# A change to a kernel

A Trainium2 kernel in raw Bass for eight cores. Each change is traced through the code before it is run; then its result is given, and at the end why.

## The inputs

From the reference program:

~~~python
kernel_name = 'mk_recurrent_d1_jaxref_2048_06e6ce'
~~~

The reference program's inputs, by name, type and shape, before any split over the cores:

~~~text
L0_attn_x: float32 [4, 4096, 2048]
L0_attn_Wq: float32 [2048, 2048]
L0_attn_Wk: float32 [2048, 2048]
L0_attn_Wv: float32 [2048, 2048]
L0_attn_Wo: float32 [2048, 2048]
L0_ffn_shared_w1: float32 [2, 2048, 1408]
L0_ffn_shared_b1: float32 [2, 1408]
L0_ffn_shared_w2: float32 [2, 1408, 2048]
L0_ffn_shared_b2: float32 [2, 2048]
L0_ffn_routed_w1: float32 [16, 2048, 1408]
L0_ffn_routed_b1: float32 [16, 1408]
L0_ffn_routed_w2: float32 [16, 1408, 2048]
L0_ffn_routed_b2: float32 [16, 2048]
L0_ffn_centroids: float32 [16, 2048]
L0_ffn_bias: float32 [16]
~~~

## The kernel

This version passes the check below. Parts that the changes do not touch are left out, as marked.

~~~python
import numpy as np
import ml_dtypes
from contextlib import ExitStack
import concourse.bass as bass
import concourse.mybir as mybir
from concourse.bass_utils import run_bass_kernel_spmd
F32 = mybir.dt.float32
BF16 = mybir.dt.bfloat16
I32 = mybir.dt.int32
AF = mybir.ActivationFunctionType
ALU = mybir.AluOpType
AX = mybir.AxisListType
D = 2048
# ... lines 14 to 17 left out
NT = 16
NTA = 20
H = 16
# ... lines 21 to 41 left out
    def sem(self, name):
        if name not in self.h:
            self.h[name] = self.ctx.enter_context(self.nc.semaphore(name))
            self.c[name] = 0
        return self.h[name]
    def inc(self, name, instr, k):
        instr.then_inc(self.sem(name), k)
        self.c[name] += k
# ... lines 50 to 53 left out
def build_program():
# ... lines 55 to 57 left out
    wqk = nc.dram_tensor("wqk", [2 * H * 128, DC * 128], F32, kind="ExternalInput").ap()
# ... lines 59 to 76 left out
    qt_d = nc.dram_tensor("qt_d", [NT * 128, H * 128], BF16, kind="Internal").ap()
    kt_d = nc.dram_tensor("kt_d", [NTA * 128, H * 128], BF16, kind="Internal").ap()
# ... lines 79 to 88 left out
    L = Ledger(nc, gctx)
# ... lines 90 to 92 left out
    stats = gctx.enter_context(nc.sbuf_tensor("stats", [128, NTA, 2], F32))
# ... lines 94 to 175 left out
    with ExitStack() as p1:
# ... lines 177 to 234 left out
        def _(v):
            prol(v)
            def normalise(tt):
                v.wait_ge(L.sem("p1_sd"), tt + 1)
                v.reciprocal(out=stats[:, tt, 1:2], in_=sdb[tt % 2][:])
                v.tensor_copy(out=stats[:, tt, 0:1], in_=mv[tt % 2][:, 0:1])
                v.drain()
# ... lines 242 to 246 left out
                i = v.tensor_scalar(out=xn32[tt % 3][:], in0=xb[tt % 3][:],
                                    scalar1=stats[:, tt, 0:1], scalar2=stats[:, tt, 1:2],
                                    op0=ALU.subtract, op1=ALU.mult)
                L.inc("p1_xn", i, 1)
            for tt in range(NTA):
# ... lines 252 to 254 left out
                v.drain()
# ... lines 256 to 261 left out
            v.drain()
# ... lines 263 to 296 left out
    with ExitStack() as p2:
# ... lines 298 to 304 left out
        units = [(hp, g, part) for part in range(2) for hp in range(H // 2)
                 for g in range(4 + part)]
        NPR = H
        pair_of = [part * (H // 2) + hp for hp, g, part in units]
        last_of = [max(u for u in range(len(units)) if pair_of[u] == k) for k in range(NPR)]
        @block.sync
        def _(sy):
# ... lines 312 to 316 left out
            for u, (hp, g, part) in enumerate(units):
                sy.wait_ge(L.sem("p2_rt"), u + 1)
                dst = kt_d if part else qt_d
                for x in range(2):
                    for k in range(2):
                        to = bass.AP(dst.tensor,
                                     (g * 512 + x * 64) * (H * 128) + (2 * hp + k) * 128,
                                     [[H * 128, 64], [128 * H * 128, 4], [1, 128]])
# ... lines 325 to 353 left out
        def _(v):
            prol(v)
            v.wait_ge(L.sem("p2_tb"), 32)
            for u, (hp, g, part) in enumerate(units):
# ... lines 358 to 360 left out
                for x, tt in ((0, tE), (1, tO)):
                    v.wait_ge(L.sem("p2_mm"), 2 * u + x + 1)
                    v.scalar_tensor_tensor(out=tt[0][:], in0=psq[u % 3][x][:], scalar=scale,
                                           in1=cs, op0=ALU.mult, op1=ALU.mult)
                    i = v.scalar_tensor_tensor(out=tt[1][:], in0=psq[u % 3][x][:], scalar=scale,
                                               in1=sn, op0=ALU.mult, op1=ALU.mult)
                L.inc("p2_ev", i, 1)
                v.drain()
# ... lines 369 to 372 left out
                i = v.tensor_tensor(out=rot[u % 3][1][:], in0=tE[1][:], in1=tO[0][:], op=ALU.add)
                L.inc("p2_rt", i, 1)
                v.drain()
        barrier(["p2_tb", "p2_mm", "p2_ev", "p2_rt", "p2_qw0", "p2_qw1", "p2_qw2"])
    with pv as pr:
# ... lines 378 to 420 left out
        def _(v):
            prol(v)
            v.tensor_tensor(out=sc[:], in0=sgr[:], in1=bc(bplane[:], [[0, NT], [1, 16]]),
                            op=ALU.add)
            v.drain()
            for r in range(KR):
                src = sc if r == 0 else cur[(r - 1) % 2]
                v.reduce_max(out=mr[:, r, :], in_=src[:], axis=AX.X)
                v.drain()
                v.tensor_tensor(out=eq[:], in0=src[:], in1=bc(mr[:, r, :], [[1, NT], [0, 16]]),
                                op=ALU.is_equal)
                v.drain()
                v.tensor_tensor(out=cand[:], in0=eq[:], in1=rev_b, op=ALU.mult)
                v.drain()
                v.reduce_max(out=mi[:], in_=cand[:], axis=AX.X)
                v.drain()
                v.tensor_tensor(out=oh[r][:], in0=cand[:], in1=bc(mi[:], [[1, NT], [0, 16]]),
                                op=ALU.is_equal)
                v.drain()
                if r < KR - 1:
                    v.scalar_tensor_tensor(out=cur[r % 2][:], in0=oh[r][:], scalar=-3e38,
                                           in1=src[:], op0=ALU.mult, op1=ALU.add)
                    v.drain()
            v.tensor_tensor(out=mk0[:], in0=oh[0][:], in1=oh[1][:], op=ALU.add)
            v.tensor_tensor(out=mk1[:], in0=oh[2][:], in1=oh[3][:], op=ALU.add)
            v.drain()
            i = v.tensor_tensor(out=mkb[:], in0=mk0[:], in1=mk1[:], op=ALU.add)
            L.inc("r_mk", i, 1)
            v.tensor_tensor(out=mkf[:], in0=mk0[:], in1=mk1[:], op=ALU.add)
            v.tensor_tensor(out=ms[0][:], in0=mr[:, 0, :], in1=mr[:, 1, :], op=ALU.add)
            v.drain()
            v.tensor_tensor(out=ms[1][:], in0=ms[0][:], in1=mr[:, 2, :], op=ALU.add)
            v.drain()
            v.tensor_tensor(out=ms[0][:], in0=ms[1][:], in1=mr[:, 3, :], op=ALU.add)
            v.drain()
            v.tensor_single_scalar(out=ms[1][:], in_=ms[0][:], scalar=1e-8, op=ALU.max)
            v.drain()
            v.reciprocal(out=rec[:], in_=ms[1][:])
            v.drain()
            v.tensor_tensor(out=gate[:], in0=mr[:], in1=bc(rec[:], [[0, KR], [1, NT]]),
                            op=ALU.mult)
            v.tensor_tensor(out=tmp3[:], in0=sc[:], in1=mkf[:], op=ALU.mult)
            v.drain()
            i = v.tensor_tensor(out=gm[:], in0=tmp3[:], in1=bc(rec[:], [[1, NT], [0, 16]]),
                                op=ALU.mult)
# ... lines 466 to 469 left out
            v.drain()
            for t_ in range(1, NT):
                v.tensor_tensor(out=off[:, t_, :], in0=off[:, t_ - 1, :],
                                in1=tot_s[:, t_ - 1, :], op=ALU.add)
                v.drain()
            v.tensor_tensor(out=nex[:], in0=off[:, NT - 1, :], in1=tot_s[:, NT - 1, :],
                            op=ALU.add)
            v.drain()
            v.tensor_tensor(out=bcmp[:], in0=bc(nex[:], [[1, 16], [0, NK]]), in1=kio_b,
                            op=ALU.is_gt)
            v.drain()
            v.reduce_sum(out=blk[:], in_=bcmp[:], axis=AX.X)
            v.drain()
            v.tensor_copy(out=cum[0][:], in_=blk[:])
            v.drain()
            for k in range(4):
                st = 1 << k
                a, b = cum[k % 2], cum[(k + 1) % 2]
                v.tensor_tensor(out=b[:, st:], in0=a[:, st:], in1=a[:, :16 - st], op=ALU.add)
                v.tensor_copy(out=b[:, :st], in_=a[:, :st])
                v.drain()
            v.tensor_tensor(out=base[:], in0=cum[0][:], in1=blk[:], op=ALU.subtract)
            v.tensor_tensor(out=slot[:], in0=pspre[:], in1=off[:], op=ALU.add)
            v.tensor_tensor(out=ecmp[:], in0=bc(cum[0][:], [[0, NBK], [1, 16]]), in1=bio_b,
                            op=ALU.is_le)
            v.drain()
            v.scalar_tensor_tensor(out=tmp3[:], in0=bc(base[:], [[0, NT], [1, 16]]),
                                   scalar=float(BT), in1=slot[:], op0=ALU.mult, op1=ALU.add)
            v.reduce_sum(out=eb[:], in_=ecmp[:], axis=AX.X)
            v.drain()
            for r in range(KR):
                v.tensor_tensor(out=oh[r][:], in0=oh[r][:], in1=tmp3[:], op=ALU.mult)
            v.drain()
            for r in range(KR):
                v.reduce_sum(out=slf[:, r, :], in_=oh[r][:], axis=AX.X)
            v.drain()
# ... lines 506 to 508 left out
            v.drain()
# ... lines 510 to 512 left out
            v.tensor_scalar(out=bidf[:], in0=widf[:], scalar1=128.0, scalar2=pcol,
                            op0=ALU.mult, op1=ALU.add)
            v.drain()
            v.memset(chg[:, NA:NA + 1], 1.0)
            v.drain()
            i = v.tensor_copy(out=bidx[:], in_=bidf[:])
            L.inc("r_bi", i, 1)
            v.scalar_tensor_tensor(out=eb[:], in0=chg[:], scalar=-SKIP, in1=bidf[:],
                                   op0=ALU.mult, op1=ALU.add)
            v.drain()
            v.tensor_single_scalar(out=widf[:], in_=eb[:], scalar=SKIP, op=ALU.add)
            v.drain()
            i = v.tensor_copy(out=widx[:], in_=widf[:])
            L.inc("r_wi", i, 1)
        def prefix_counts(t):
            t.wait_ge(L.sem("r_mk"), 1)
            i = t.matmul(pspre[:].rearrange("p t e -> p (t e)"), upb[:],
                         mkb[:].rearrange("p t e -> p (t e)"), start=True, stop=True)
            L.inc("r_pre", i, 1)
            i = t.matmul(pstot[:].rearrange("p t e -> p (t e)"), ones2[:],
                         mkb[:].rearrange("p t e -> p (t e)"), start=True, stop=True)
            L.inc("r_pre", i, 1)
        def gates_T(t, q4):
            if q4 == 0:
                t.wait_ge(L.sem("r_gm"), 1)
            for k in range(4):
                i = t.transpose(out=psgt[:, k * 128:(k + 1) * 128],
                                in_=gm[:, q4 * 4 + k, :], identity=iden32[:])
            L.inc("r_gt", i, 1)
        @block.tensor
        def _(t):
            prol(t)
            for gv in range(4 * NTA):
                do, tt = divmod(gv, NTA)
                if tt == 0:
                    t.wait_ge(L.sem(f"v_wd{do % 2}"), 32 * (do // 2 + 1))
                if gv == 12:
                    prefix_counts(t)
                if gv in (16, 20, 24, 28):
                    if gv > 16:
                        t.wait_ge(L.sem("r_gte"), (gv - 16) // 4)
                    gates_T(t, (gv - 16) // 4)
                if gv >= 3:
                    t.wait_ge(L.sem("v_ev"), gv - 2)
                for dc in range(DC):
                    i = t.matmul(psv[gv % 3][:], xnT_sl(tt, dc), wvb[do % 2][:, dc, :],
                                 start=(dc == 0), stop=(dc == DC - 1))
                L.inc("v_mm", i, 1)
        @block.scalar
        def _(s):
            prol(s)
            for gv in range(4 * NTA):
                if gv in (17, 21, 25, 29):
                    q4 = (gv - 17) // 4
                    s.wait_ge(L.sem("r_gt"), q4 + 1)
                    i = s.copy(out=GTb[0:16, q4 * 512:(q4 + 1) * 512], in_=psgt[:])
                    L.inc("r_gte", i, 1)
                s.wait_ge(L.sem("v_mm"), gv + 1)
                if gv >= 4:
                    s.wait_ge(L.sem(f"v_st{gv % 4}"), 16 * (gv // 4))
                i = s.copy(out=vstg[gv % 4][:], in_=psv[gv % 3][:])
                L.inc("v_ev", i, 1)
        @block.gpsimd
        def _(g):
            prol(g)
            g.memset(zerf[:], 0.0)
            i = g.memset(zer[:], 0)
            L.inc("r_z", i, 1)
            g.wait_ge(L.sem("r_z"), 1)
            i = g.dma_start(out=inv_d.rearrange("(p c) o -> p (c o)", p=128), in_=zer[:])
            L.inc("r_zd", i, 16)
            i = g.dma_start(out=sg_d.rearrange("(p c) o -> p (c o)", p=128), in_=zerf[:])
            L.inc("r_zd", i, 16)
            g.wait_ge(L.sem("r_zd"), 32)
            g.wait_ge(L.sem("r_sl"), 1)
            for r in range(KR):
                for t_ in range(NT):
                    i = g.indirect_dma_start(
                        out=inv_d,
                        out_offset=bass.IndirectOffsetOnAxis(ap=slot_i[:, r, t_:t_ + 1], axis=0),
                        in_=tokid[:, t_:t_ + 1], in_offset=None)
                    L.inc("r_sct", i, 16)
            g.wait_ge(L.sem("v_mm"), NTA)
            load_wv(g, 2)
            g.wait_ge(L.sem("v_mm"), 2 * NTA)
            load_wv(g, 3)
# ... lines 599 to 611 stand in the diff
                L.inc(f"v_st{gv % 4}", i, 16)
            sy.wait_ge(L.sem("r_gte"), 4)
            i = sy.dma_start(out=gtb_d, in_=GTb[:])
            L.inc("r_gtd", i, 16)
            sy.wait_ge(L.sem("r_sct"), L.n("r_sct"))
            with nc.allow_non_contiguous_dma(reason="one token number per row"):
                i = sy.dma_start(out=inv_s[:],
                                 in_=inv_d.rearrange("(c p) o -> p (c o)", p=128))
            L.inc("r_inv", i, 16)
        barrier(["r_inv", "r_wi", "r_gtd", "v_st0", "v_st1",
                 "v_st2", "v_st3", "v_xt"])
    sC.close()
    sB.close()
    sA.close()
    sW = ExitStack()
    w1A = [sW.enter_context(nc.sbuf_tensor(f"w1A_{g}", [128, DC, 128 * (hi - lo)], BF16))
           for g, (lo, hi) in enumerate(W1G)]
    with ExitStack() as p4:
        def buf(name, shape, dt):
            return p4.enter_context(nc.sbuf_tensor(name, shape, dt))
        wo_s = buf("wo_s", [128, H, D], BF16)
        masks = buf("masks", [128, 25, 128], BF16)
        kts = [buf(f"kts{i}", [128, H * 128], BF16) for i in range(6)]
        vs = [buf(f"vs{i}", [128, D], BF16) for i in range(6)]
        qts = [buf(f"qts{i}", [128, H * 128], BF16) for i in range(2)]
        sst = [buf(f"sst{i}", [128, 512], BF16) for i in range(3)]
        aoT = [buf(f"aoT{i}", [128, H, 128], BF16) for i in range(2)]
        pa = [buf(f"pa{i}", [128, 640], BF16) for i in range(2)]
        pan = [buf(f"pan{i}", [128, 640], BF16) for i in range(2)]
        ptb = [buf(f"ptb{i}", [128, 640], BF16) for i in range(2)]
        negm = [buf(f"negm{i}", [128, 1], F32) for i in range(2)]
        smx = [buf(f"smx{i}", [128, 1], F32) for i in range(2)]
        rcx = [buf(f"rcx{i}", [128, 1], F32) for i in range(2)]
        pss = [p4.enter_context(nc.psum_tensor(f"pss{i}", [128, 1024], F32)) for i in range(2)]
        pspt = [p4.enter_context(nc.psum_tensor(f"pspt{i}", [128, 1024], BF16)) for i in range(2)]
        psao = p4.enter_context(nc.psum_tensor("psao", [128, 512], F32))
        psw = p4.enter_context(nc.psum_tensor("psw", [128, 512], F32))
        NU = NT * H
        WLAG = 20
        @block.sync
        def _(sy):
            prol(sy)
            def load_q(qt):
                if qt >= 2:
# ... lines 656 to 668 stand in the diff
                i = sy.dma_start(out=s_d[qt * 128:(qt + 1) * 128, do * 512:(do + 1) * 512],
# ... lines 670 to 683 stand in the diff
                if w >= 0 and w % 4 == 3 and w < NU:
                    store(w // 4)
        @block.gpsimd
        def _(g_):
# ... lines 688 to 701 stand in the diff
                    in_offset=bass.IndirectOffsetOnAxis(ap=bidx[:, k:k + 1], axis=0))
                L.inc("r_b1", i, 16)
            for r in range(KR):
                for t_ in range(NT):
                    i = g_.indirect_dma_start(
                        out=sg_d,
                        out_offset=bass.IndirectOffsetOnAxis(ap=slot_i[:, r, t_:t_ + 1], axis=0),
                        in_=gate[:, r, t_:t_ + 1], in_offset=None)
                    L.inc("r_sgs", i, 16)
            g_.wait_ge(L.sem("r_sgs"), L.n("r_sgs"))
            with nc.allow_non_contiguous_dma(reason="one gate per row"):
                i = g_.dma_start(out=gate_s[:], in_=sg_d.rearrange("(c p) o -> p (c o)", p=128))
            L.inc("r_sgl", i, 16)
        def ntb_v(n):
            return (n + 2) // 3
        def ntb_a(n):
            return n - ntb_v(n)
        @block.tensor
        def _(t):
            prol(t)
            def scores(u):
# ... lines 723 to 729 stand in the diff
                for d in range(5):
                    t.matmul(pss[u % 2][:, d * 128:(d + 1) * 128],
                             qts[qt % 2][:, h * 128:(h + 1) * 128],
                             kts[(qt + d) % 6][:, h * 128:(h + 1) * 128],
                             start=(d == 0 or d == 4), stop=False)
                dlist = range(5) if qt < 4 else (0, 4)
                tc = min(qt, 4)
                for d in dlist:
                    last_b0 = (d == max(x for x in dlist if x < 4))
                    i = t.matmul(pss[u % 2][:, d * 128:(d + 1) * 128], idenb[:],
                                 masks[:, tc * 5 + d, :],
                                 start=False, stop=(last_b0 or d == 4))
                L.inc("a_smm", i, 1)
            def transposes(j):
                t.wait_ge(L.sem("a_pan"), j + 1)
                if j >= 2:
                    t.wait_ge(L.sem("a_pte"), ntb_a(j - 1))
                    t.wait_ge(L.sem("a_ptv"), ntb_v(j - 1))
                for d in range(5):
                    i = t.transpose(out=pspt[j % 2][:, d * 128:(d + 1) * 128],
                                    in_=pan[j % 2][:, d * 128:(d + 1) * 128],
                                    identity=idenb[:])
                L.inc("a_tmm", i, 1)
            def values(j):
# ... lines 754 to 759 stand in the diff
                    i = t.matmul(psao[:, 0:128], vs[(qt + d) % 6][:, h * 128:(h + 1) * 128],
                                 ptb[j % 2][:, d * 128:(d + 1) * 128],
                                 start=(d == 0), stop=(d == 4))
                L.inc("a_avm", i, 1)
            def project(w):
                qt, i16 = divmod(w, 16)
                do, q4 = divmod(i16, 4)
                if w == 0:
                    t.wait_ge(L.sem("a_wo"), L.n("a_wo"))
                if i16 == 0:
                    t.wait_ge(L.sem("a_aoe"), H * (qt + 1))
                if q4 == 0 and w >= 4:
                    t.wait_ge(L.sem("a_sev"), w // 4)
                for h2 in range(4 * q4, 4 * q4 + 4):
                    i = t.matmul(psw[:], aoT[qt % 2][:, h2, :], wo_s[:, h2, do * 512:(do + 1) * 512],
                                 start=(h2 == 0), stop=(h2 == H - 1))
                L.inc("a_wmm", i, 1)
            t.wait_ge(L.sem("a_mk"), 16)
            for u in range(NU + WLAG):
                if u < NU:
                    scores(u)
                if 0 <= u - 2 < NU:
                    transposes(u - 2)
                if u >= WLAG:
                    project(u - WLAG)
                if 0 <= u - 3 < NU:
                    values(u - 3)
        @block.vector
        def _(v):
            prol(v)
            for u in range(NU + WLAG):
                if u < NU:
                    v.wait_ge(L.sem("a_smm"), u + 1)
                    i = v.reduce_max(out=negm[u % 2][:], in_=pss[u % 2][:, 0:640],
                                     axis=AX.X, negate=True)
                    L.inc("a_mx", i, 1)
                j = u - 2
                if 0 <= j < NU and j % 3 == 0:
                    v.wait_ge(L.sem("a_tmm"), j + 1)
                    if j >= 2:
                        v.wait_ge(L.sem("a_avm"), j - 1)
                    i = v.tensor_copy(out=ptb[j % 2][:], in_=pspt[j % 2][:, 0:640])
                    L.inc("a_ptv", i, 1)
                j = u - 1
                if 0 <= j < NU:
                    v.wait_ge(L.sem("a_ex"), j + 1)
                    v.reciprocal(out=rcx[j % 2][:], in_=smx[j % 2][:])
                    v.drain()
                    if j >= 2:
                        v.wait_ge(L.sem("a_tmm"), j - 1)
                    i = v.tensor_single_scalar(out=pan[j % 2][:], in_=pa[j % 2][:],
                                               scalar=rcx[j % 2][:, 0:1], op=ALU.mult)
                    L.inc("a_pan", i, 1)
                w = u - WLAG
                if w >= 0 and w % 4 == 3:
                    e = w // 4
                    v.wait_ge(L.sem("a_wmm"), w + 1)
                    if e >= 3:
                        v.wait_ge(L.sem(f"a_st{e % 3}"), 16 * (e // 3))
                    i = v.tensor_copy(out=sst[e % 3][:], in_=psw[:])
                    L.inc("a_sev", i, 1)
        @block.scalar
        def _(s):
            prol(s)
            for u in range(NU + WLAG):
                j = u - 4
                if 0 <= j < NU:
                    qt, h = divmod(j, H)
                    s.wait_ge(L.sem("a_avm"), j + 1)
                    if h == 0 and qt >= 2:
                        s.wait_ge(L.sem("a_wmm"), 16 * (qt - 1))
                    i = s.copy(out=aoT[qt % 2][:, h, :], in_=psao[:, 0:128])
                    L.inc("a_aoe", i, 1)
                j = u - 2
                if 0 <= j < NU and j % 3:
                    s.wait_ge(L.sem("a_tmm"), j + 1)
                    if j >= 2:
                        s.wait_ge(L.sem("a_avm"), j - 1)
                    i = s.copy(out=ptb[j % 2][:], in_=pspt[j % 2][:, 0:640])
                    L.inc("a_pte", i, 1)
# ... lines 840 to 853 left out
    with ExitStack() as p5:
# ... lines 855 to 868 left out
        def _(g_):
# ... lines 870 to 872 left out
            def load_x(n):
                if n >= 2:
                    g_.wait_ge(L.sem("p5_tr"), 2 * (n - 1))
                b = seq[n][1]
                i = g_.indirect_dma_start(
                    out=xg[n % 2][:], out_offset=None, in_=xnr_d,
                    in_offset=bass.IndirectOffsetOnAxis(ap=inv_s[:, b:b + 1], axis=0))
                L.inc(f"p5_xg{n % 2}", i, 16)
# ... lines 881 to 898 left out
            load_x(0)
            for n in range(NBK):
# ... lines 901 to 903 left out
                if n + 1 < NBK:
                    load_x(n + 1)
# ... lines 906 to 973 left out
        def _(v):
# ... lines 975 to 981 left out
            for n in range(NBK):
# ... lines 983 to 985 left out
                for do in range(4):
# ... lines 987 to 991 left out
                    i = v.tensor_single_scalar(
                        out=ystg[do // 2][:, do % 2 * 512:(do % 2 + 1) * 512],
                        in_=psy[gy % 3][:], scalar=gate_s[:, b:b + 1], op=ALU.mult)
# ... lines 995 to 1007 left out
    NM = 16
    NACC = 6
    order = []
    for m in range(NM):
# ... lines 1012 to 1015 left out
    with ExitStack() as p6:
# ... lines 1017 to 1020 left out
        acc = [buf(f"acc{i}", [128, D], F32) for i in range(NACC)]
        x6 = [buf(f"x6_{i}", [128, D], F32) for i in range(2)]
# ... lines 1023 to 1029 left out
        def stored(z):
            p = z // NT
            return 16 * len([y for y in range(p * NT, z + 1) if y % NACC == z % NACC])
        def gathers(z):
            return 16 * sum(3 if y < NT else 1 for y in range(z + 1) if y % NACC == z % NACC)
        def freed(eng, z):
            if z >= NACC:
                name = "f_as" if z - NACC < NT else "f_ow"
                eng.wait_ge(L.sem(f"{name}{z % NACC}"), stored(z - NACC))
        @block.gpsimd
        def _(g_):
            prol(g_)
            def gather(z, r):
                q = z % NACC
                if r == 0:
                    freed(g_, z)
                elif r < 3:
                    g_.wait_ge(L.sem(f"f_yg{q}"), gathers(z) - 16 * (3 - r))
                else:
                    g_.wait_ge(L.sem(f"f_al{q}"),
                               16 * len([y for y in range(NT, z + 1) if y % NACC == q]))
                i_ = z % NT
                i = g_.indirect_dma_start(
                    out=acc[q][:], out_offset=None, in_=y_d,
                    in_offset=bass.IndirectOffsetOnAxis(ap=slot_i[:, r, i_:i_ + 1], axis=0),
                    compute_op=ALU.bypass if r == 0 else ALU.add)
                L.inc(f"f_yg{q}", i, 16)
            i = g_.dma_start(out=b2b[:], in_=b2h)
            L.inc("f_b2", i, 16)
            for m in range(NT // 2 + 1):
                for mm, r in ((m, 0), (m - 1, 2), (m, 1)):
                    if 0 <= mm < NT // 2:
                        gather(2 * mm, r)
                        gather(2 * mm + 1, r)
            for g in range(4):
                g_.wait_ge(L.sem("f_hmm"), FCN * 7 + W1G[g][1])
                i = g_.dma_start(out=w1A[g][:].rearrange("p dc f -> p (dc f)"),
                                 in_=w1t[g][128:256, :])
                L.inc(f"w1A{g}", i, 16)
            for do in range(4):
                g_.wait_ge(L.sem("f_ymm"), 8 * 7 + 2 * (do + 1))
                i = g_.dma_start(out=w2A[do][:].rearrange("p fc d -> p (fc d)"),
                                 in_=w2t[do][128:256, :])
                L.inc(f"w2A{do}", i, 16)
            for z in range(NT, 2 * NT):
                gather(z, 3)
        @block.tensor
        def _(t):
            prol(t)
            def first(m):
                p = m // 8
                t.wait_ge(L.sem(f"f_xt{m % 2}"), 16 * (m // 2 + 1))
                for g, (lo, hi) in enumerate(W1G):
                    t.wait_ge(L.sem(f"w1A{g}"), 16 * (nA + 1 + p))
                    for fc in range(lo, hi):
                        gh = m * FCN + fc
                        if gh >= 4:
                            t.wait_ge(L.sem("f_hev"), gh - 3)
                        for dc in range(DC):
                            i = t.matmul(psf[gh % 4][:, :256],
                                         w1A[g][:, dc, (fc - lo) * 128:(fc - lo + 1) * 128],
                                         xt[m % 2][:, dc, :], start=(dc == 0), stop=(dc == DC - 1))
                        L.inc("f_hmm", i, 1)
            def second(m):
                p, j = divmod(m, 8)
                t.wait_ge(L.sem("f_hev"), FCN * (m + 1))
                if m == 0:
                    t.wait_ge(L.sem("f_b2"), 16)
                    t.wait_ge(L.sem("f_gt"), 16)
                for do in range(4):
                    t.wait_ge(L.sem(f"w2A{do}"), 16 * (nA + 1 + p))
                    for hf in range(2):
                        gy = 8 * m + 2 * do + hf
                        if gy >= 4:
                            t.wait_ge(L.sem("f_yev"), gy - 3)
                        for fc in range(FCN):
                            i = t.matmul(psz[gy % 4][:], hS[m % 2][:, fc, hf * 128:(hf + 1) * 128],
                                         w2A[do][:, fc, :], start=(fc == 0),
                                         stop=(fc == FCN - 1 and p == 1))
                        if p == 0:
                            tok0 = j * 256 + hf * 128
                            i = t.matmul(psz[gy % 4][:], gtb[:, tok0:tok0 + 128],
                                         b2b[:, do * 512:(do + 1) * 512],
                                         start=False, stop=True)
                        L.inc("f_ymm", i, 1)
            for what, m in order:
                if what == "F":
                    first(m)
                else:
                    second(m)
        @block.scalar
        def _(s):
# ... lines 1122 to 1128 stand in the diff
            s.wait_ge(L.sem("f_nm"), 1)
            todo = []
            for what, m in order:
                if what == "S":
                    if m >= NM // 2:
                        todo += [2 * m, 2 * m + 1]
                    continue
                if m >= 2:
                    s.wait_ge(L.sem("f_ymm"), 8 * (m - 1))
                for fc in range(FCN):
                    if fc in (2, 4, 6, 8) and todo:
                        silu(todo.pop(0))
                    gh = m * FCN + fc
                    s.wait_ge(L.sem("f_hmm"), gh + 1)
                    i = s.activation(out=hS[m % 2][:, fc, :], in_=psf[gh % 4][:, :256],
                                     func=AF.Relu, bias=b1s[:, m // 8, fc:fc + 1])
                    L.inc("f_hev", i, 1)
            for z in todo:
                silu(z)
        @block.vector
        def _(v):
            prol(v)
            i = v.scalar_tensor_tensor(out=nmr[:], in0=stats[:, 4:, 0], scalar=-1.0,
                                       in1=stats[:, 4:, 1], op0=ALU.mult, op1=ALU.mult)
            L.inc("f_nm", i, 1)
            def finish(z):
                a, i_ = acc[z % NACC], z - NT
                v.wait_ge(L.sem("f_si"), i_ + 1)
# ... lines 1157 to 1174 stand in the diff
                    for hf in range(2):
                        gy = 8 * m + 2 * do + hf
                        v.wait_ge(L.sem("f_ymm"), gy + 1)
                        a = acc[(2 * m + hf) % NACC][:, do * 512:(do + 1) * 512]
                        i = v.tensor_tensor(out=a, in0=psz[gy % 4][:], in1=a, op=ALU.add)
                        L.inc("f_yev", i, 1)
            todo = []
            for what, m in order:
                if what == "F":
                    for z in todo:
                        finish(z)
                    todo = []
                    prepare(2 * m)
                    prepare(2 * m + 1)
# ... lines 1189 to 1194 stand in the diff
        @block.sync
        def _(sy):
            prol(sy)
            def rows(i_):
                return slice(i_ * 128, (i_ + 1) * 128)
            def load_xt(m):
                if m >= NM:
                    return
                if m >= 2:
                    sy.wait_ge(L.sem("f_hmm"), FCN * (m - 1))
                j = m % 8
                i = sy.dma_start(out=xt[m % 2][:].rearrange("p dc t -> p (dc t)"),
# ... lines 1207 to 1215 stand in the diff
            def load_s(i_):
                if i_ >= 2:
                    sy.wait_ge(L.sem("f_fin"), i_ - 1)
                i = sy.dma_start(out=s6[i_ % 2][:], in_=s_d[rows(i_), :])
                L.inc(f"f_s{i_ % 2}", i, 16)
            def store_acc(z):
                sy.wait_ge(L.sem("f_yev"), 8 * (z // 2 + 1))
                i = sy.dma_start(out=acc_d[rows(z), :], in_=acc[z % NACC][:])
                L.inc(f"f_as{z % NACC}", i, 16)
            def load_acc(z):
                freed(sy, z)
                sy.wait_ge(L.sem(f"f_as{(z - NT) % NACC}"), stored(z - NT))
                i = sy.dma_start(out=acc[z % NACC][:], in_=acc_d[rows(z - NT), :])
                L.inc(f"f_al{z % NACC}", i, 16)
            def store_out(z):
                sy.wait_ge(L.sem("f_fin"), z - NT + 1)
                i = sy.dma_start(out=outh[rows(z - NT), :], in_=acc[z % NACC][:])
                L.inc(f"f_ow{z % NACC}", i, 16)
            def finished(z):
                store_out(z)
                if z + 2 < 2 * NT:
                    load_x(z + 2)
                    load_s(z + 2 - NT)
            load_xt(0)
# ... lines 1240 to 1247 stand in the diff
                    for z in todo:
                        finished(z)
                    for z in todo:
# ... lines 1251 to 1259 stand in the diff
                        store_acc(z)
                        if z + NACC >= NT:
                            load_acc(z + NACC)
                    if m == NM // 2 - 1:
                        load_s(0)
                        load_s(1)
                else:
                    todo += [2 * m, 2 * m + 1]
            for z in todo:
                finished(z)
            for q in range(NACC):
                sy.wait_ge(L.sem(f"f_ow{q}"), L.n(f"f_ow{q}"))
    sW.close()
    sF.close()
    gctx.close()
    return nc
def _host_constants(hf):
    P0 = hf * 2048
    pos = np.maximum(P0 - HALO + np.arange(TK), 0).astype(np.float64)
    inv = 10000.0 ** (-(np.arange(0, DH, 2, dtype=np.float64)) / DH)
    ang = pos[None, :] * inv[:, None]
    c = np.cos(ang)
    sn = np.sin(ang)
    cosf = np.empty((128, TK), np.float32)
    sinf = np.empty((128, TK), np.float32)
    cosf[:64], cosf[64:] = c, c
    sinf[:64], sinf[64:] = sn, sn
    ii = np.arange(128)[:, None]
    jj = np.arange(128)[None, :]
    masks = np.zeros((128, 25, 128), np.float32)
    for tc in range(5):
        for d in range(5):
            m = np.zeros((128, 128), np.float32)
            if d == 0:
                m[~(jj > ii) * np.ones((128, 128), bool)] = 0.0
                m = np.where(jj > ii, 0.0, -1e9).astype(np.float32)
            elif d == 4:
                m = np.where(jj <= ii, 0.0, -1e9).astype(np.float32)
            if hf == 0 and tc < 4 and tc + d <= 3:
                m[:] = -1e9
            masks[:, tc * 5 + d, :] = m
    masksb = masks.reshape(128, 25 * 128)
    return cosf, sinf, masksb
def _expert_tables(w1, w2, b1):
    a1 = w1.reshape(NE, DC, 128, FF).transpose(0, 2, 1, 3)
    w1t = [np.ascontiguousarray(a1[:, :, :, lo * 128:hi * 128]).reshape(WROWS, -1)
           for lo, hi in W1G]
    a2 = w2.reshape(NE, FCN, 128, D).transpose(0, 2, 1, 3)
    w2t = [np.ascontiguousarray(a2[:, :, :, do * 512:(do + 1) * 512]).reshape(WROWS, -1)
           for do in range(4)]
    b1t = np.ascontiguousarray(b1.reshape(NE, FCN, 128).transpose(0, 2, 1)).reshape(WROWS, FCN)
    return w1t, w2t, b1t
def _route_constants():
    p = np.arange(128)
    upper = (p[:, None] < p[None, :]).astype(np.float32)
    rconst = np.zeros((128, 16 + NK + NBK + 1), np.float32)
    rconst[:, 0:16] = 16 - np.arange(16)
    rconst[:, 16:16 + NK] = BT * np.arange(NK)
    rconst[:, 16 + NK:16 + NK + NBK] = np.arange(NBK)
    rconst[:, 16 + NK + NBK] = 2 * 128 + p
    tokid = (p[:, None] + 128 * np.arange(NT)[None, :]).astype(np.int32)
    return upper, rconst, tokid
def prep_inputs(L0_attn_x, L0_attn_Wq, L0_attn_Wk, L0_attn_Wv, L0_attn_Wo,
                L0_ffn_shared_w1, L0_ffn_shared_b1, L0_ffn_shared_w2, L0_ffn_shared_b2,
                L0_ffn_routed_w1, L0_ffn_routed_b1, L0_ffn_routed_w2, L0_ffn_routed_b2,
                L0_ffn_centroids, L0_ffn_bias):
    x = np.ascontiguousarray(np.asarray(L0_attn_x, dtype=np.float32))
    wqk = np.concatenate([np.asarray(L0_attn_Wq, np.float32), np.asarray(L0_attn_Wk, np.float32)])
    wqk = wqk.reshape(H, 2, 64, 2, D).transpose(0, 3, 1, 2, 4)
    wqk = np.ascontiguousarray(wqk.reshape(2 * H, 128, DC, 128).transpose(0, 3, 2, 1)
                               .reshape(2 * H * 128, DC * 128))
    wvT = np.ascontiguousarray(np.asarray(L0_attn_Wv, np.float32).T)
    woT = np.ascontiguousarray(np.asarray(L0_attn_Wo, np.float32).T)
    w1 = np.concatenate([np.asarray(L0_ffn_shared_w1, np.float32),
                         np.asarray(L0_ffn_routed_w1, np.float32)], 0)
    w2 = np.concatenate([np.asarray(L0_ffn_shared_w2, np.float32),
                         np.asarray(L0_ffn_routed_w2, np.float32)], 0)
    b1 = np.concatenate([np.asarray(L0_ffn_shared_b1, np.float32),
                         np.asarray(L0_ffn_routed_b1, np.float32)], 0)
    w1t, w2t, b1t = _expert_tables(w1, w2, b1)
# ... lines 1340 to 1373 left out
~~~

## The check

Each version is built for the chip and then run in the instruction-level simulator with its race detector on. The run must end, and the outputs must be finite and agree with the reference within bounds. A version can fail by a data race, a semaphore race, a deadlock, NaN or inf, wrong values, a read of memory that it has not written, or a refusal by the build. The simulator fills memory that was never written with NaN and refuses most reads of bytes that still belong to an earlier tile.

## Change 1, to the kernel above

~~~diff
--- before.py
+++ after.py
@@ -599,13 +599,15 @@
         @block.sync
         def _(sy):
             prol(sy)
-            for j in range(NT // 2):
+            def store_xt(j):
                 i = sy.dma_start(
                     out=xnT_d[j * 128:(j + 1) * 128, :].rearrange("p (dc t) -> p dc t", dc=DC),
                     in_=xnT[:, :, j * 256:(j + 1) * 256])
                 L.inc("v_xt", i, 16)
             for gv in range(4 * NTA):
                 do, tt = divmod(gv, NTA)
+                if gv % 6 == 5 and 3 <= gv // 6 < 3 + NT // 2:
+                    store_xt(gv // 6 - 3)
                 sy.wait_ge(L.sem("v_ev"), gv + 1)
                 i = sy.dma_start(out=v_d[tt * 128:(tt + 1) * 128, do * 512:(do + 1) * 512],
                                  in_=vstg[gv % 4][:])
@@ -656,13 +658,16 @@
                     sy.wait_ge(L.sem("a_smm"), H * (qt - 1))
                 i = sy.dma_start(out=qts[qt % 2][:], in_=qt_d[qt * 128:(qt + 1) * 128, :])
                 L.inc(f"a_q{qt % 2}", i, 16)
-            def load_kv(kt):
+            def load_k(kt):
+                if kt >= 6:
+                    sy.wait_ge(L.sem("a_smm"), H * (kt - 5))
+                i = sy.dma_start(out=kts[kt % 6][:], in_=kt_d[kt * 128:(kt + 1) * 128, :])
+                L.inc(f"a_k{kt % 6}", i, 16)
+            def load_v(kt):
                 if kt >= 6:
                     sy.wait_ge(L.sem("a_avm"), H * (kt - 5))
-                i = sy.dma_start(out=kts[kt % 6][:], in_=kt_d[kt * 128:(kt + 1) * 128, :])
-                L.inc(f"a_kv{kt % 6}", i, 16)
                 i = sy.dma_start(out=vs[kt % 6][:], in_=v_d[kt * 128:(kt + 1) * 128, :])
-                L.inc(f"a_kv{kt % 6}", i, 16)
+                L.inc(f"a_v{kt % 6}", i, 16)
             def store(e):
                 qt, do = divmod(e, 4)
                 sy.wait_ge(L.sem("a_sev"), e + 1)
@@ -670,14 +675,19 @@
                                  in_=sst[e % 3][:])
                 L.inc(f"a_st{e % 3}", i, 16)
             load_q(0)
-            for kt in range(6):
-                load_kv(kt)
+            for kt in range(5):
+                load_k(kt)
+            for kt in range(5):
+                load_v(kt)
+            load_k(5)
             load_q(1)
+            load_v(5)
             for u in range(NU + WLAG + 4):
                 qt, i16 = divmod(u, 16)
                 if i16 == 4 and 1 <= qt < NT:
                     if qt + 5 < NTA:
-                        load_kv(qt + 5)
+                        load_k(qt + 5)
+                        load_v(qt + 5)
                     if qt + 1 < NT:
                         load_q(qt + 1)
                 w = u - WLAG - 2
@@ -688,14 +698,17 @@
             prol(g_)
             i = g_.dma_start(out=masks[:].rearrange("p a t -> p (a t)"), in_=maskh)
             L.inc("a_mk", i, 16)
+            g_.wait_ge(L.sem("a_smm"), 1)
             for h in range(H):
                 i = g_.dma_start(out=wo_s[:, h, :], in_=woT[h * 128:(h + 1) * 128, :])
                 L.inc("a_wo", i, 16)
+            g_.wait_ge(L.sem("a_smm"), 4 * H)
             for g in range(4):
                 i = g_.indirect_dma_start(
                     out=w1A[g][:].rearrange("p dc f -> p (dc f)"), out_offset=None, in_=w1t[g],
                     in_offset=bass.IndirectOffsetOnAxis(ap=widx[:, 0:1], axis=0))
                 L.inc(f"w1A{g}", i, 16)
+            g_.wait_ge(L.sem("a_smm"), 6 * H)
             for k in range(NBK):
                 i = g_.indirect_dma_start(
                     out=b1r[:, k, :], out_offset=None, in_=b1t,
@@ -723,7 +736,7 @@
                 qt, h = divmod(u, H)
                 if h == 0:
                     for kt in range(qt, qt + 5):
-                        t.wait_ge(L.sem(f"a_kv{kt % 6}"), 32 * (kt // 6 + 1))
+                        t.wait_ge(L.sem(f"a_k{kt % 6}"), 16 * (kt // 6 + 1))
                     t.wait_ge(L.sem(f"a_q{qt % 2}"), 16 * (qt // 2 + 1))
                 if u >= 2:
                     t.wait_ge(L.sem("a_ex"), u - 1)
@@ -754,6 +767,9 @@
                 qt, h = divmod(j, H)
                 t.wait_ge(L.sem("a_pte"), ntb_a(j + 1))
                 t.wait_ge(L.sem("a_ptv"), ntb_v(j + 1))
+                if h == 0:
+                    for kt in range(qt, qt + 5):
+                        t.wait_ge(L.sem(f"a_v{kt % 6}"), 16 * (kt // 6 + 1))
                 if j >= 1:
                     t.wait_ge(L.sem("a_aoe"), j)
                 for d in range(5):
@@ -1122,7 +1138,7 @@
             prol(s)
             def silu(z):
                 q = z % NACC
-                s.wait_ge(L.sem("f_yev"), 8 * (z // 2 + 1))
+                s.wait_ge(L.sem("f_xu"), z - NT + 1)
                 i = s.activation(out=acc[q][:], in_=acc[q][:], func=AF.Silu,
                                  bias=nmr[:, z - NT:z - NT + 1])
                 L.inc("f_si", i, 1)
@@ -1157,18 +1173,16 @@
                 v.wait_ge(L.sem(f"f_s{i_ % 2}"), 16 * (i_ // 2 + 1))
                 v.tensor_tensor(out=a[:], in0=a[:], in1=s6[i_ % 2][:], op=ALU.mult)
                 v.drain()
-                v.wait_ge(L.sem(f"f_x{z % 2}"), 16 * (z // 2 + 1))
                 i = v.tensor_tensor(out=a[:], in0=a[:], in1=x6[z % 2][:], op=ALU.add)
                 L.inc("f_fin", i, 1)
             def prepare(z):
                 v.wait_ge(L.sem(f"f_yg{z % NACC}"), gathers(z))
-                if z < NT:
-                    v.wait_ge(L.sem(f"f_x{z % 2}"), 16 * (z // 2 + 1))
-                    i = v.scalar_tensor_tensor(out=acc[z % NACC][:], in0=x6[z % 2][:],
-                                               scalar=stats[:, z + 4, 1:2],
-                                               in1=acc[z % NACC][:],
-                                               op0=ALU.mult, op1=ALU.add)
-                    L.inc("f_xu", i, 1)
+            def add_x(z):
+                v.wait_ge(L.sem(f"f_x{z % 2}"), 16 * ((z - NT) // 2 + 1))
+                i = v.scalar_tensor_tensor(out=acc[z % NACC][:], in0=x6[z % 2][:],
+                                           scalar=stats[:, z - NT + 4, 1:2],
+                                           in1=acc[z % NACC][:], op0=ALU.mult, op1=ALU.add)
+                L.inc("f_xu", i, 1)
             def add_products(m):
                 v.drain()
                 for do in range(4):
@@ -1189,6 +1203,9 @@
                 else:
                     add_products(m)
                     if m >= NM // 2:
+                        v.drain()
+                        add_x(2 * m)
+                        add_x(2 * m + 1)
                         todo += [2 * m, 2 * m + 1]
             for z in todo:
                 finish(z)
@@ -1207,9 +1224,7 @@
                                  in_=xnT_d[j * 128:(j + 1) * 128, :])
                 L.inc(f"f_xt{m % 2}", i, 16)
             def load_x(z):
-                if 2 <= z < NT + 2:
-                    sy.wait_ge(L.sem("f_xu"), z - 1)
-                elif z >= NT + 2:
+                if z >= NT + 2:
                     sy.wait_ge(L.sem("f_fin"), z - NT - 1)
                 i = sy.dma_start(out=x6[z % 2][:], in_=x_own[rows(z % NT), :])
                 L.inc(f"f_x{z % 2}", i, 16)
@@ -1240,8 +1255,8 @@
             load_xt(1)
             i = sy.dma_start(out=gtb[:], in_=gtb_d)
             L.inc("f_gt", i, 16)
-            load_x(0)
-            load_x(1)
+            load_x(NT)
+            load_x(NT + 1)
             todo = []
             for what, m in order:
                 if what == "F":
@@ -1251,9 +1266,6 @@
                         if z + NACC < 2 * NT:
                             load_acc(z + NACC)
                     todo = []
-                    if m < NM // 2:
-                        load_x(2 * m + 2)
-                        load_x(2 * m + 3)
                     load_xt(m + 2)
                 elif m < NM // 2:
                     for z in (2 * m, 2 * m + 1):
~~~

### Trace

1. The diff, hunk by hunk.
 - pv sync: the eight `xnT` to `xnT_d` stores move into the `gv` loop (`v_xt`).
 - p4 sync: `load_kv` is split into `load_k` (`kts`, `a_k0..5`, waits on `a_smm`) and `load_v` (`vs`, `a_v0..5`, waits on `a_avm`); the first loads are reordered.
 - p4 gpsimd: three waits on `a_smm`, of 1, 64 and 96.
 - p4 tensor: `scores` waits on `a_k`, `values` on `a_v`.
 - p6 scalar: `silu` waits on `f_xu` instead of `f_yev`.
 - p6 vector: the x update leaves `prepare` for `add_x`, run after `add_products(m)` for m >= 8; `finish` loses its `f_x` wait.
 - p6 sync: `load_x` now runs only for z = 16..31; the loads for z < 16 are gone.

2. Are all eight `store_xt` issued? `gv % 6 == 5 and 3 <= gv // 6 < 11` gives gv = 23, 29, ..., 65, so j = 0..7, within 80 trips. The `v_xt` total is still 128 when the closing `barrier([... "v_xt"])` names it, before `sC`, `sB` and `sA` close. The source `xnT` is only read in this phase by the printed matmuls. Closed.

3. May `load_k(kt)` overwrite `kts[kt % 6]` early? The previous owner is kt-6, whose last reader is query tile kt-6 with d = 0. For kt = 6 the wait is `a_smm` >= 16, all heads of tile 0. For kt = 19 it is 224, all heads of tile 13. `a_smm` sits on the last mask matmul of a unit, and the Trainium skill's TensorE page says matmuls start and complete in program order, so the `kts` reads are done. `values` does not read `kts`. Closed by `sy.wait_ge(L.sem("a_smm"), H * (kt - 5))`.

4. Do the new counts fit? Slot kt%6 gets one load of 16 each for `a_k` and `a_v`, and the waits are `16 * (kt // 6 + 1)`. Tile 0: kt 0..4 wait 16. Tile 2: kt = 6 waits 32 on slot 0, and kt 2..5 wait 16. Tile 15: kt = 15..19 wait 48, 48, 48, 64, 64; slot 0 has been loaded for 0, 6, 12, 18, which is 64. A later load into a slot follows the `a_smm` or `a_avm` count of the tile that waited for the earlier one, so one wait cannot be met by different loads. `values` takes the `a_v` wait before its first `vs` read at h = 0. Whether the p4 closing barrier names `a_kv` stands in lines left out; six more semaphores cannot be totalled from the printed lines against the 256 on the core, of which some are reserved.

5. Can p4 lock up? At sync trip u = 16*qt+4, `load_v(qt+5)` waits for `a_avm` >= 16*qt, which comes from tensor trip 16*qt+2 and needs only V tiles up to qt+3. Tile qt+1 starts scoring at trip 16*qt+16, after `load_k` and `load_q` can issue. For gpsimd, `a_smm` >= 1 needs only masks, K and Q. `project(0)` at trip 20 needs `a_wo`, which starts after trip 0. No printed wait in p4 needs `w1A` or `b1r`, so the waits of 64 and 96 are reachable. Closed.

6. p6 data: is the moved x update still correct? The old code added `x6 * stats[:, z+4, 1]` to rows z < 16 before the first-pass products. The new code adds `stats[:, z - NT + 4, 1:2]` times x to rows z = 16..31, which hold the same tokens after `load_acc` and `gather(z, 3)`. `silu` with bias `nmr` follows on `f_xu` >= z-15. `add_x(16)` yields `f_xu` = 1, which matches `silu(16)`. The `v.drain()` before `add_x` follows the `add_products` writes to `acc`. Addition order alone changes.

7. `x6` slots: z = 16 goes to slot 0, 17 to slot 1, 18 to slot 0. x is now held from `add_x(z)` to `finish(z)`, since `finish` still reads `in1=x6[z % 2][:]`. The reload waits on `sy.wait_ge(L.sem("f_fin"), z - NT - 1)`; for z = 18 this is 1, which is `finish(16)`. So no overwrite happens early. `finish` may drop its `f_x` wait because `add_x` took it earlier on the same queue. The consequence is a new dependency: `add_x(z+2)` can run only after `finish(z)`. Does the vector queue always put `finish(z)` first?

8. On vector, `finish` runs only at an "F" entry or after the loop, while `add_x` runs at an "S" entry with m >= 8. Two S entries in a row with m >= 8 therefore break it. The filling of `order` is in lines 1012 to 1015, left out, so its shape has to come from the printed consumers.

9. Evidence on `order`. There are two kinds of entry, so F and S can be staggered. `NACC = 6` is three pairs of accumulators: one being prepared for F(m), one awaiting S(m-1), one awaiting `finish` of m-2. With S(m) directly after F(m), two pairs would do. `hS` and `xt` are double buffered, and F(m) waits `f_ymm` >= 8*(m-1), i.e. S(m-2), which allows S(m-1) to come after F(m). A lag of two is impossible: gpsimd issues `gather(4, 2)` after `gather(6, 0)`, which waits for the store of row block 0, so `prepare(4)` at F2 needs S0 earlier in the vector queue. The consistent reading is F0, F1, S0, F2, S1, ..., F15, S14, S15. This is inferred, since strict alternation would also satisfy the printed waits.

10. Middle trip in that order: S8 runs `add_x(16)` and `add_x(17)`. At F10 vector runs `finish(16)` and `finish(17)` once scalar has done `silu(16)` and `silu(17)` inside F10. Sync at F10 runs `finished`, which loads x 18 and 19. S9 then runs `add_x(18)`. `f_x0` has 32 and the wait is 16*(2//2+1) = 32. The middle proceeds.

11. Tail: at F15 `todo` is 26, 27, so `f_fin` becomes 12. Sync loads x 28 and 29. S14 runs `add_x(28)` with wait 16*(12//2+1) = 112 on `f_x0`; loads 16, 18, ..., 28 are seven, 112, met. Then S15 follows without an F: `add_products(15)` and `add_x(30)`, waiting for `f_x0` >= 16*(14//2+1) = 128.

12. Who supplies the eighth load? Only `finished(28)` on sync, in `for z in todo` after the loop: `store_out(28)` waits `f_fin` >= 13, then `load_x(30)` waits `f_fin` >= 13. The thirteenth `f_fin` comes from `finish(28)`, which stands behind the blocked `add_x(30)` in vector's strict FIFO queue. Vector waits for sync, sync for vector. Scalar can do `silu(28)`, which releases neither. The older code had no such cycle, because pass-two x was waited for inside `finish(z)`, after the finishes of the previous pair.

13. Weighing. p4 and pv close on their counts. The one fault is in p6: two x buffers held from `add_x` to `finish`, with a pipelined tail that processes two S entries before any finish. If the hidden order is staggered by one, the cycle is certain on every schedule. Strict F/S alternation would escape it, and three accumulator pairs argue against that. The forecast is a hang at the end of p6, with `f_x0` at 112 against 128.

Verdict before the run: it deadlocks (chance of passing: 10 in 100).

### Result

The version deadlocked.

~~~text
DeadlockException: Deadlock detected!
simulate(): machine quiescent with 5 timeline(s) still parked — deadlock:
  Core 0: DVE waits for SP, SP waits for DVE.
  Core 0: DVE is stuck at I-50772 (EventSemaphore, just before kernel.py:1182): f_x0 (Sem240) is 16 and must be >= 32. SP I-51083 (DMACopy, kernel.py:1229) would add 16, but comes 3 instructions after I-51080, where SP is stuck; 6 more instructions would add to it.
  Core 0: SP is stuck at I-51080 (EventSemaphore, just before kernel.py:1247): f_fin (Sem243) is 0 and must be >= 1. DVE I-50780 (TensorTensor, kernel.py:1176) would add 1, but comes 8 instructions after I-50772, where DVE is stuck; 15 more instructions would add to it.
  Core 0: PL is stuck at I-45391 (EventSemaphore, just before kernel.py:1068): f_al4 (Sem226) is 16 and must be >= 32. SP I-51106 (DMACopy, kernel.py:1243) would add 16, but comes 26 instructions after I-51080, where SP is stuck; 1 more instruction would add to it.
  Core 0: PE is stuck at I-48587 (EventSemaphore, just before kernel.py:1105): f_hev (Sem233) is 116 and must be >= 117. ACT I-50422 (Activation, kernel.py:1159) would add 1, but comes 3 instructions after I-50419, where ACT is stuck; 59 more instructions would add to it.
  Core 0: ACT is stuck at I-50419 (EventSemaphore, just before kernel.py:1142): f_xu (Sem238) is 2 and must be >= 3. DVE I-50773 (TensorScalarPtr, kernel.py:1182) would add 1, but comes 1 instruction after I-50772, where DVE is stuck; 13 more instructions would add to it.
~~~

## Trying a fix

Step 8 found it: two S entries in a row. DVE stands at `add_x(18)` with `f_x0` 16 against 32; SP's `load_x(18)` needs `f_fin` >= 1, which `finish(16)`, 8 instructions later on DVE, supplies. The vector queue must finish the older pair before `add_x`.

~~~diff
--- before.py
+++ after.py
@@ -1204,8 +1204,10 @@
                     add_products(m)
                     if m >= NM // 2:
+                        for z in todo:
+                            finish(z)
                         v.drain()
                         add_x(2 * m)
                         add_x(2 * m + 1)
-                        todo += [2 * m, 2 * m + 1]
+                        todo = [2 * m, 2 * m + 1]
             for z in todo:
                 finish(z)
~~~

`finish(16)` and `finish(17)` now precede `add_x(18)`, so SP can reload both `x6` slots. They need `silu(16)` and `silu(17)`, which ACT has already run before its stop at `f_xu` >= 3; PE needs only `add_products(9)`, which stays in front. At the tail ACT serves 28 and 29 first. Counts and space are unchanged. The risk left is a fault later in p6 that the deadlock hid. Chance of passing: 90 in 100.

The patched version passed the check.

The run confirms that the wait cycle is gone and no hidden p6 fault follows; the patched version was not run on a chip. The patch cures the fault and keeps the single x load per row block and both `x6` slots. Vector now stays in S9 until scalar has run `silu(17)` inside F10. "ACT serves 28 and 29 first" rests on the left-out filling of `order`.

## Why change 1 failed

The rule comes from the code: `x6` has two slots, the change holds each from `add_x` to `finish`, and on an in-order queue `finish(z)` must precede `add_x(z + 2)`, whose load reuses the slot of z. Before the change, pass-two x was waited for and read only inside `finish`. A chip would very likely hang too (not run): the Trainium skill's page on debugging hangs lists unsatisfiable semaphore waits as a usual cause.

The trace in hindsight. Step 8 decided it: "Two S entries in a row with m >= 8 therefore break it". The mechanism in step 12 is right, its place is not.

False: step 9, "F15, S14, S15" as the only adjacent pair. `f_hev` totals 116 + 1 + 59 = 176 = 16 × 11, so scalar stops in F10 at fc = 6, its third silu there; S8 and S9 therefore both stand between F9 and F10. Step 10, "The middle proceeds": it stops in S9. Step 11, "seven, 112, met": only one load of slot 0 ever lands, and `f_fin` never leaves 0, so it does not become 12. Step 12, "Only `finished(28)` on sync": the missing load is in `finished(16)`. Step 13, "at the end of p6, with `f_x0` at 112 against 128": it is 16 against 32.

Step 9 guessed at left-out lines. Reaching p6 settles the doubt of step 4 about the semaphore count and bears out step 5: p4 did not lock up. The pass of the patched version bears out steps 6 and 7 on the moved x update and the slot reloads.

To carry over. When a change makes a double-buffered tile live from one step to a later one on an in-order queue, list every two trips of the first step that use the same slot one after the other, and check that the release of the older use is issued before the wait of the newer one.
